# A change to a kernel

A Trainium2 kernel in raw Bass. Each change is traced through the code before it is run; then its result is given, and at the end why.

## The inputs

From the reference program:

~~~python
kernel_name = 'mk_seq_preln_d2_jaxref_r8_4417a1'
~~~

The reference program's inputs, by name, type and shape:

~~~text
L0_attn_x: float32 [2, 1024, 128]
L0_attn_ln1_g: float32 [2, 128]
L0_attn_ln1_b: float32 [2, 128]
L0_attn_ln2_g: float32 [2, 128]
L0_attn_ln2_b: float32 [2, 128]
L0_attn_wq: float32 [2, 128, 128]
L0_attn_bq: float32 [2, 128]
L0_attn_wk: float32 [2, 128, 128]
L0_attn_bk: float32 [2, 128]
L0_attn_wv: float32 [2, 128, 128]
L0_attn_bv: float32 [2, 128]
L0_attn_wo: float32 [2, 128, 128]
L0_attn_w1: float32 [2, 128, 512]
L0_attn_b1: float32 [2, 512]
L0_attn_w2: float32 [2, 512, 128]
L0_ffn_wqkv: float32 [2, 128, 1536]
L0_ffn_q_scale: float32 [2, 64]
L0_ffn_k_scale: float32 [2, 64]
L0_ffn_wo: float32 [2, 512, 128]
L0_ffn_ln_g: float32 [2, 128]
L0_ffn_ln_b: float32 [2, 128]
L0_ffn_w1: float32 [2, 128, 682]
L0_ffn_b1: float32 [2, 682]
L0_ffn_w2: float32 [2, 341, 128]
L0_ffn_b2: float32 [2, 128]
L1_attn_qkv_w: float32 [128, 384]
L1_attn_qkv_b: float32 [384]
L1_attn_rq_w: float32 [128, 32]
L1_attn_rq_b: float32 [32]
L1_attn_rkv_w: float32 [128, 64]
L1_attn_rkv_b: float32 [64]
L1_attn_rout_w: float32 [32, 128]
L1_attn_rout_b: float32 [128]
L1_attn_out_w: float32 [128, 128]
L1_attn_out_b: float32 [128]
L1_attn_gl_w: float32 [8, 1]
L1_attn_gr_w: float32 [8, 1]
L1_ffn_Wr: float32 [128, 64]
L1_ffn_br: float32 [64]
L1_ffn_Wup: float32 [64, 128, 32]
L1_ffn_bup: float32 [64, 32]
L1_ffn_Wgate: float32 [64, 128, 32]
L1_ffn_bgate: float32 [64, 32]
L1_ffn_Wdown: float32 [64, 32, 128]
L1_ffn_bdown: float32 [64, 128]
~~~

## The kernel

This version passes the check below. Parts that the changes do not touch are left out, as marked.

~~~python
from collections import namedtuple
from contextlib import ExitStack
import numpy as np
import concourse.bass as bass
from concourse import mybir
P = 128
T = 2048
SEQ = 1024
NB = T // SEQ
NT = T // P
TPS = SEQ // P
CH = 512
NCH = T // CH
# ... lines 14 to 23 left out
NGRP = T // GROUP
BUDGET = NGRP * 16
EBLK = E * EH // P
# ... lines 27 to 36 left out
def build(nc, a, out):
    ctx = ExitStack()
    with ctx, nc.allow_non_contiguous_dma(reason="biases as columns, one element per partition"):
        uses = {}
        def sb(name, shape, dt=F32, stack=ctx):
            uses[name] = uses.get(name, 0) + 1
            return stack.enter_context(nc.sbuf_tensor(name if uses[name] == 1 else f"{name}_{uses[name]}", shape, dt))
        groups = {}
        def sems(phase, names, stack=ctx):
            if (phase, stack) not in groups:
                groups[phase, stack] = [stack.enter_context(nc.semaphore(f"{phase}_{n}")) for n in names.split()]
            return groups[phase, stack]
# ... lines 49 to 62 left out
        psb = ctx.enter_context(nc.psum_tensor("psb", [P, 8, CH], F32))
        X = sb("X", [P, T])
        H = sb("H", [P, T])
        XL = sb("XL", [P, T])
# ... lines 67 to 73 left out
        bank = [psb[:, i, :] for i in range(8)]
        def cs(c):
            return slice(c * CH, (c + 1) * CH)
        loaded, turned, kept, made = sems("start", "loaded turned kept made")
# ... lines 78 to 109 left out
        def layer_norm(tag, src, dst, gain=None, bias=None, loads=None, shift=False, add=None, shifted=None, then=None):
            g = loaded, moved, centred, squared, held, var_rdy, std_rdy, inv, spread, scaled, normed = sems(
                f"norm{'even' if int(tag[1:]) % 2 == 0 else 'odd'}", "loaded moved centred squared held var_rdy std_rdy inv spread scaled normed")
            with ExitStack() as st:
                xc = sb(f"{tag}_xc", [P, T], stack=st)
                sq = sb(f"{tag}_sq", [P, T], stack=st)
                rstd = sb(f"{tag}_rstd", [P, NT], stack=st)
                with nc.Block() as block:
# ... lines 118 to 130 left out
                    def _(pe):
                        def deviate(c):
                            if add is not None:
                                pe.wait_ge(moved, c + 1)
                            if shift:
                                o = 1 if c * CH % SEQ == 0 else 0
                                pe.matmul(bank[c], centres[0][:], src[:, cs(c)], start=True, stop=False)
                                last = pe.matmul(psb[:, c, o:CH], centres[1][:], src[:, c * CH + o - 1:(c + 1) * CH - 1], start=False, stop=True)
# ... lines 139 to 146 left out
                        def distribute(c):
# ... lines 148 to 153 left out
                            last.then_inc(spread, 1)
# ... lines 155 to 176 left out
                    def _(act):
# ... lines 178 to 181 left out
                        def root(h):
                            act.wait_ge(var_rdy, 2 * h + 2)
                            act.activation(rstd[:, 8 * h:8 * h + 8], psb[:, 4 + h, 0:8], ACT.Sqrt, bias=eps[:, 0:1]).then_inc(std_rdy, 1)
# ... lines 185 to 190 left out
                        def finish(c):
                            act.wait_ge(scaled, c + 1)
                            act.activation(dst[:, cs(c)], dst[:, cs(c)], ACT.Identity, bias=bias).then_inc(normed, 1)
# ... lines 194 to 209 left out
                    def _(dve):
# ... lines 211 to 219 left out
                        def scale(c):
                            dve.wait_ge(spread, c + 1)
# ... lines 222 to 242 left out
        def project_add(tag, weights, sources, dst):
            g = summed, added = sems("project", "summed added")
            with nc.Block() as block:
                @block.tensor
                def _(pe):
                    for c in range(NCH):
                        for j, w in enumerate(weights):
                            last = pe.matmul(bank[c], w, sources[j][:, cs(c)], start=(j == 0), stop=(j == len(weights) - 1))
                        last.then_inc(summed, 1)
                @block.vector
                def _(dve):
                    for c in range(NCH):
                        dve.wait_ge(summed, c + 1)
                        dve.tensor_tensor(dst[:, cs(c)], dst[:, cs(c)], bank[c], ALU.add).then_inc(added, 1)
            clear(g)
        def full_attention(tag, QH, QL, KH, KL, V, scale, result, bias, loads):
            KB = SEQ // P
            units = [(n, h) for n in range(NT) for h in range(2)]
            NU = len(units)
            NP = 4
            g = (scored, maxed, negated, exped, inverted, scaled, turned, kept_a, kept_v, mixed, put_out, loaded) = sems(
                "full", "scored maxed negated exped inverted scaled turned kept_a kept_v mixed put_out loaded")
            with ExitStack() as st:
# ... lines 266 to 275 left out
                with nc.Block() as block:
# ... lines 277 to 280 left out
                    def _(pool):
                        for u in range(NU):
# ... lines 283 to 287 left out
                    def _(pe):
                        def scores(u):
# ... lines 290 to 293 left out
                            for i, (q, k) in enumerate(((QH, KH), (QH, KL), (QL, KH))):
                                for a2 in range(2):
                                    r = slice(64 * a2, 64 * a2 + 64)
                                    keys = slice(b * SEQ + a2 * CH, b * SEQ + (a2 + 1) * CH)
# ... lines 298 to 322 left out
                        for u in range(NU + 1):
                            if u + 2 < NU:
# ... lines 325 to 331 left out
                    def _(dve):
# ... lines 333 to 349 left out
                        def put(n):
                            dve.wait_ge(mixed, n + 1)
                            dve.tensor_scalar(result[:, n * P:(n + 1) * P], psb[:, 6 + n % 2, 0:P], bias, None, ALU.add).then_inc(put_out, 1)
                        top(0)
                        top(1)
                        for u in range(NU + 1):
                            if u < NU:
                                invert(u)
                            if u + 2 < NU:
# ... lines 359 to 365 left out
                    def _(act):
                        def exp(u):
# ... lines 368 to 372 left out
                            act.activation(pr[:, u % NP, :], sview(u), ACT.Exp, bias=nm[:, u % 2:u % 2 + 1], scale=scale,
# ... lines 374 to 380 left out
                        for u in range(NU + 1):
                            if u + 1 < NU:
# ... lines 383 to 386 left out
        def window_attention(tag, Q, K, V, VS, masks, prs, pt, scale, weights, dst):
# ... lines 388 to 391 left out
            g = (scored, maxed, negated, exped, inverted, scaled, turned, kept_a, kept_v, mixed, normed, summed, added) = sems(
                "windows", "scored maxed negated exped inverted scaled turned kept_a kept_v mixed normed summed added")
            with ExitStack() as st:
# ... lines 395 to 398 left out
                def first_token(n):
                    b, half, j = groups[n]
                    return b * SEQ + half * CH
                def sview(n):
                    return psb[:, 2 * (n % 2):2 * (n % 2) + 2, :].rearrange("p a (w n) -> p (a w) n", n=P)
                with nc.Block() as block:
# ... lines 405 to 412 left out
                    def _(pe):
# ... lines 414 to 441 left out
                        def mix(n):
# ... lines 443 to 448 left out
                            for w in range(HW):
                                tile, odd = divmod(t // 64 + w, 2)
# ... lines 451 to 455 left out
                        def project(c):
# ... lines 457 to 460 left out
                            last.then_inc(summed, 1)
# ... lines 462 to 476 left out
                    def _(dve):
# ... lines 478 to 494 left out
                        def put(n):
# ... lines 496 to 498 left out
                            dve.tensor_copy(Q[:, j, t:t + CH], bank[6 + n % 2]).then_inc(normed, 1)
                        def add(c):
                            dve.wait_ge(summed, c + 1)
# ... lines 502 to 519 left out
                    def _(act):
                        def exp(n):
# ... lines 522 to 526 left out
                            for w in range(HW):
                                last = act.activation(prs[n % NP][:, w, :], sview(n)[:, w, :], ACT.Exp, bias=nm[:, n % 2, w:w + 1], scale=scale,
# ... lines 529 to 542 left out
        def local_maxima(tag, Q, KM, masks, ends, first, MT):
            NG = 2 * NT
            g = scored, maxed, split, turned, moved, cleared = sems("maxima", "scored maxed split turned moved cleared")
            with ExitStack() as st:
# ... lines 547 to 554 left out
                with nc.Block() as block:
                    @block.tensor
                    def _(pe):
                        def turn(n, k):
                            pe.wait_ge(split, 5 * (n + 1))
# ... lines 560 to 566 left out
                        def scores(k):
                            n, half = divmod(k, 2)
                            b, t = divmod(n, TPS)
# ... lines 570 to 604 left out
                    def _(dve):
# ... lines 606 to 609 left out
                        for k in range(NG):
                            n, half = divmod(k, 2)
# ... lines 612 to 618 left out
                    def _(pool):
                        pool.memset(parts[:], 0.0).then_inc(cleared, 1)
                        pool.wait_ge(cleared, 1)
                        for n in range(NT):
                            step = chain(pool, split, 5 * n)
# ... lines 624 to 633 left out
        def local_attention(tag, K, QM, VM, MT, masks, minus, ident2, halves, scale, result, bias, acc):
            NG = 2 * NT
            NP = 2
            g = scored, exped, mixed, cleared, added, parted, joined, swapped, biased, inverted, normed = sems(
                "local", "scored exped mixed cleared added parted joined swapped biased inverted normed")
            with ExitStack() as st:
# ... lines 640 to 646 left out
                with nc.Block() as block:
                    @block.gpsimd
                    def _(pool):
                        pool.memset(acc, 0.0).then_inc(cleared, 1)
                        for n in range(NT):
# ... lines 652 to 655 left out
                            for i in range(2):
                                if n or i:
                                    pool.wait_ge(joined, 2 * n + i)
# ... lines 659 to 662 left out
                                pool.tensor_tensor(j[:, i, :], m[:, 0, :], m[:, 1, :], ALU.add).then_inc(joined, 1)
                    @block.tensor
                    def _(pe):
                        def scores(k, side):
                            n, half = divmod(k, 2)
                            b, t = divmod(n, TPS)
# ... lines 669 to 691 left out
                        def mix(k):
                            n, half = divmod(k, 2)
# ... lines 694 to 722 left out
                    def _(dve):
# ... lines 724 to 731 left out
                        def norm(n):
                            own, total = (both[:, n % 2, i, :] for i in range(2))
                            dve.wait_ge(joined, 2 * n + 2)
# ... lines 735 to 738 left out
                            dve.scalar_tensor_tensor(out=own, in0=sums[:], scalar=bias, in1=own, op0=ALU.mult, op1=ALU.add).then_inc(biased, 1)
# ... lines 740 to 764 left out
        mask = sb("F_mask", [P, 2, CH], BF16, stack=fst)
# ... lines 766 to 801 left out
        def shift_upper(act, src, dst, c):
            o = c * CH + (1 if c * CH % SEQ == 0 else 0)
            act.activation(dst[P // 2:P, o:(c + 1) * CH], src[P // 2:P, o - 1:(c + 1) * CH - 1], ACT.Copy)
        HEADS, DH = 2, 64
        with ExitStack() as st:
# ... lines 807 to 829 left out
            layer_norm("n0", X, H, loads=lambda sp, sem: issue(sp, sem, attention_weights(0) + [(rot[:], a["c_rot"])]))
            for l in range(LAYERS):
                with ExitStack() as sa:
                    QH = sb("A_QH", [P, HEADS, T], F32R, stack=sa)
                    QL = sb("A_QL", [P, HEADS, T], F32R, stack=sa)
                    KH = sb("A_KH", [P, HEADS, T], F32R, stack=sa)
                    KL = sb("A_KL", [P, HEADS, T], F32R, stack=sa)
                    V = sb("A_V", [P, NT * HEADS * DH], stack=sa)
                    att = sb("A_att", [P, T], stack=sa)
                    V3 = V[:, :].rearrange("p (g w) -> p g w", w=DH)
                    g = loaded, q_rdy, k_rdy, q_out, k_out, q_upper, k_upper, q_rest, k_rest, v_rdy, v_out = sems(
                        "A1", "loaded q_rdy k_rdy q_out k_out q_upper k_upper q_rest k_rest v_rdy v_out", st)
                    with ExitStack() as sc:
                        qf = sb("A_qf", [P, 2, CH], stack=sc)
                        kf = sb("A_kf", [P, 2, CH], stack=sc)
# ... lines 845 to 863 left out
                        def combine(dve, scale):
                            def rest(n):
                                c, h = divmod(n, 2)
                                dve.wait_ge(q_upper, n + 1)
                                dve.tensor_tensor(QL[:, h, cs(c)], qf[:, h, :], QH[:, h, cs(c)], ALU.subtract).then_inc(q_rest, 1)
                            for c in range(NCH):
                                o = (c * CH) % SEQ
                                for h in range(HEADS):
# ... lines 872 to 876 left out
                                    dve.scalar_tensor_tensor(out=qf[:, h, :], in0=bank[h], scalar=bq[:, h:h + 1],
                                                             in1=rot[:, o:o + CH], op0=ALU.add, op1=ALU.mult).then_inc(q_out, 1)
                                    dve.wait_ge(k_rdy, n + 1)
                                    dve.scalar_tensor_tensor(out=kf[:, h, :], in0=bank[2 + h], scalar=bk[:, h:h + 1],
                                                             in1=rot[:, o:o + CH], op0=ALU.add, op1=ALU.mult).then_inc(k_out, 1)
# ... lines 882 to 886 left out
                        def side(pool):
                            for n in range(2 * NCH):
                                c, h = divmod(n, 2)
# ... lines 890 to 906 left out
                        layer_norm("n1", H, XL, g1[:, 0:1], b1n[:, 0:1],
# ... lines 908 to 911 left out
                    project_add("A3", [wo[:]], [att], H)
                g = loaded, hid_rdy, sloped, sig_rdy, hid_out, sum_rdy, added, tabled = sems("A4", "loaded hid_rdy sloped sig_rdy hid_out sum_rdy added tabled", st)
                with ExitStack() as sa:
                    sg = sb("A_sg", [P, 2, CH], stack=sa)
                    hb = sb("A_hb", [P, 2, CH], stack=sa)
# ... lines 917 to 921 left out
                    def multiply(pe, ready, distribute):
                        def down(u):
                            c, j = divmod(u, 4)
# ... lines 925 to 927 left out
                        for u in range(4 * NCH):
                            c, j = divmod(u, 4)
# ... lines 930 to 939 left out
                    def activate(act, finish):
# ... lines 941 to 943 left out
                        for u in range(4 * NCH):
# ... lines 945 to 947 left out
                            act.activation(sg[:, u % 2, :], bank[u % 4], ACT.Sigmoid, bias=bhs[:, u % 4:u % 4 + 1],
# ... lines 949 to 951 left out
                    def combine(dve, scale):
                        dve.tensor_scalar(bhs[:], bh[:], 1.702, None, ALU.mult).then_inc(sloped, 1)
                        def add(c):
                            dve.wait_ge(sum_rdy, 4 * c + 4)
                            dve.tensor_tensor(H[:, cs(c)], H[:, cs(c)], bank[4 + c], ALU.add).then_inc(added, 1)
# ... lines 957 to 968 left out
                    layer_norm("n2", H, XL, g2[:, 0:1], b2n[:, 0:1],
# ... lines 970 to 974 left out
        with ExitStack() as st:
            layer_norm("n3", X, H, add=H, shifted=XL)
            for l in range(LAYERS):
                with ExitStack() as sa:
                    QT = sb("F_Q", [P, 4, T], stack=sa)
                    KT = sb("F_K", [P, 4, P + T], stack=sa)
                    V = sb("F_V", [P, NT, HEADS, DH], stack=sa)
                    VS = sb("F_VS", [P, NT, HEADS, DH], stack=sa)
                    g = (loaded, zeroed, staged, made, squared, v_kept, summed, rooted, inv, roped, unit, turned, q_kept, k_kept,
                         dstep, v_moved) = sems("F1", "loaded zeroed staged made squared v_kept summed rooted inv roped unit "
                                                "turned q_kept k_kept dstep v_moved", st)
                    with ExitStack() as sc, nc.Block() as block:
# ... lines 987 to 1005 left out
                        def _(pool):
# ... lines 1007 to 1010 left out
                            def finish(n, o, first):
                                pool.wait_ge(roped, n + 1)
                                pool.tensor_tensor(rs[:, o, :], rs[:, o, :], rc[:, o, :], ALU.add).then_inc(unit, 1)
                                pool.wait_ge(unit, 2 * n + 1)
                                pool.wait_ge(inv, n + 1)
                                pool.tensor_tensor(rs[:, o, :].rearrange("p (h d) -> p h d", d=DH), rs[:, o, :].rearrange("p (h d) -> p h d", d=DH),
                                                   rn[:, o, :].unsqueeze(2).broadcast_to([P, 2 * HEADS, DH]), ALU.mult).then_inc(unit, 1)
# ... lines 1018 to 1023 left out
                        def _(pe):
# ... lines 1025 to 1034 left out
                            def turn(n, o, first):
                                pe.wait_ge(unit, 2 * n + 2)
# ... lines 1037 to 1054 left out
                        def _(dve):
                            def rope(n, o, first):
                                dve.wait_ge(squared, n + 1)
                                if not first:
                                    dve.wait_ge(unit, 2 * n - 2)
# ... lines 1060 to 1068 left out
                                dve.tensor_scalar(rn[:, o, :], sums, 1e-24, None, ALU.max).then_inc(summed, 1)
# ... lines 1070 to 1082 left out
                        def _(act):
                            def stage(n, o):
                                act.activation(hst[:, o, :], hs[:, ds(n * P, P)], ACT.Copy).then_inc(staged, 1)
                            def tile(n, o, first, last):
                                act.wait_ge(made, n + 1)
                                if not first:
                                    act.wait_ge(summed, n - 1)
# ... lines 1090 to 1093 left out
                                act.wait_ge(summed, n + 1)
# ... lines 1095 to 1116 left out
                    window_attention("F2", QT, KT, V, VS, mask, [u.rearrange("p (w n) -> p w n", n=P) for u in (XL[:, 0:2 * CH], XL[:, 2 * CH:T])]
                                     + [raw[:, o, :, :].rearrange("p s (w n) -> p (s w) n", n=P) for o in range(2)],
                                     tab[:, :, :, :].rearrange("p o s (w n) -> p o (s w) n", n=P), 8.0,
                                     [F_wo[:, j, :] for j in range(4)], H)
                g = loaded, drawn, a_rdy, g_rdy, gelu_rdy, hid_out, sum_rdy, added, tabled = sems(
# ... lines 1122 to 1126 left out
                with ExitStack() as sa:
                    gl = sb("F_gl", [P, 2, CH], stack=sa)
                    hb = sb("F_hb", [P, 2, CH], stack=sa)
                    NJ = len(FFN_BLOCKS)
                    NU = NCH * NJ
# ... lines 1132 to 1135 left out
                    def side(pool):
# ... lines 1137 to 1139 left out
                        for c in range(NCH):
                            pool.wait_ge(added, c + 1)
                            shift_lower(pool, H, XL, c)
# ... lines 1143 to 1150 left out
                    def multiply(pe, ready, distribute):
                        def down(u):
                            c, j = divmod(u, NJ)
# ... lines 1154 to 1156 left out
                        for u in range(NU):
                            c, j = divmod(u, NJ)
# ... lines 1159 to 1169 left out
                        down(NU - 1)
# ... lines 1171 to 1173 left out
                    def activate(act, finish):
                        act.activation(warm[:], eps[:, 0:1], ACT.Gelu)
                        finish(0)
                        for u in range(NU):
# ... lines 1178 to 1182 left out
                            act.activation(gl[0:m, u % 2, :], psb[0:m, 2 * (u % 2), :], ACT.Gelu, bias=bag[0:m, 3 + j:4 + j]).then_inc(gelu_rdy, 1)
                            if u < 3:
                                finish(1 + u)
                            if more and u > NJ and u % NJ == 2:
                                act.wait_ge(added, u // NJ)
                                shift_upper(act, H, XL, u // NJ - 1)
                        if more:
                            act.wait_ge(added, NCH)
                            shift_upper(act, H, XL, NCH - 1)
                    def combine(dve, scale):
                        def add(c):
                            dve.wait_ge(sum_rdy, NJ * c + NJ)
                            dve.scalar_tensor_tensor(out=H[:, cs(c)], in0=bank[4 + c], scalar=bo[:, 0:1], in1=H[:, cs(c)],
                                                     op0=ALU.add, op1=ALU.add).then_inc(added, 1)
                            if more and c % 2 == 0:
                                dve.memset(XL[P // 2:P, c * CH:c * CH + 1], 0.0)
                        scale(2)
                        for u in range(NU):
# ... lines 1201 to 1213 left out
                    layer_norm("n4", H, XL, lg[:, 0:1], lb[:, 0:1], shift=True,
# ... lines 1215 to 1218 left out
        with ExitStack() as st:
# ... lines 1220 to 1232 left out
            LT = H
            LO = sb("G_LO4", [P, CH], stack=st)
# ... lines 1235 to 1248 left out
            with ExitStack() as sa:
                KN = sb("G_KN", [P, T], stack=sa)
                QM = sb("G_QM", [P, 4, T + P], stack=sa)
                bits = sb("G_bits", [P, 64 + 4 * WIDE + 256 + 256 + 128], BF16, stack=sa)
                sk = sa.enter_context(ExitStack())
                QN = sb("G_Q", [P, T], stack=sk)
                KM = sb("G_K", [P, 4, NB, P + SEQ], stack=sk)
                g = loaded, qk_rdy, q_out, k_out, v_rdy, v_out, masked = sems("G1", "loaded qk_rdy q_out k_out v_rdy v_out masked", st)
# ... lines 1257 to 1279 left out
                def combine(dve, scale):
# ... lines 1281 to 1283 left out
                    dve.memset(QM[:, :, T:T + P], 0.0)
                    dve.wait_ge(loaded, LOADED)
                    for c in range(NCH):
                        b, x = divmod(c * CH, SEQ)
# ... lines 1288 to 1291 left out
                        for h in range(4):
                            last = dve.tensor_scalar(KM[:, h, b, P + x:P + x + CH], KN[:, cs(c)], rows[:, h:h + 1], None, ALU.mult)
# ... lines 1294 to 1296 left out
                def activate(act, finish):
                    act.wait_ge(loaded, LOADED)
                    for c in range(NCH):
                        o = 3 * (c % 2)
                        act.wait_ge(qk_rdy, 2 * c + 1)
                        act.activation(QN[:, cs(c)], bank[o], ACT.Identity, bias=bqkv[:, 0:1]).then_inc(q_out, 1)
                        act.wait_ge(qk_rdy, 2 * c + 2)
                        act.activation(KN[:, cs(c)], bank[o + 1], ACT.Identity, bias=bqkv[:, 1:2]).then_inc(k_out, 1)
# ... lines 1305 to 1309 left out
                        act.activation(QM[:, 0, cs(c)], QN[:, cs(c)], ACT.Identity, scale=rows[:, 0:1])
                layer_norm("n5", X, XL, add=H, then=Stage(g, fetch, None, multiply, activate, combine))
# ... lines 1312 to 1317 left out
                acc = sb("G_acc", [P, 2, T], stack=sa)
# ... lines 1319 to 1321 left out
            g = (loaded, pooled, rq_rdy, proj, rq_out, keyed, valued, scored, maxed, split, turned, moved, rescored, exped, mixed,
                 inverted, normed, emptied) = sems(
                "G3", "loaded pooled rq_rdy proj rq_out keyed valued scored maxed split turned moved rescored exped mixed "
                "inverted normed emptied", st)
            with ExitStack() as sa, nc.Block() as block:
# ... lines 1327 to 1329 left out
                rq = sb("G_rq", [P, CH], stack=sa)
# ... lines 1331 to 1336 left out
                mt = sb("G_lmt", [P, CH], BF16, stack=sa)
                pr = sb("G_lpr", [P, 2, T], stack=sa)
                inv = sb("G_linv", [P, CH], stack=sa)
# ... lines 1340 to 1350 left out
                def _(dve):
# ... lines 1352 to 1371 left out
                    step = chain(dve, split)
# ... lines 1373 to 1376 left out
                    dve.tensor_copy(parts[:, :, 2, :], rest[:, 1, :, :]).then_inc(split, 1)
# ... lines 1378 to 1391 left out
                def _(pe):
# ... lines 1393 to 1423 left out
                    pe.wait_ge(split, 5)
# ... lines 1425 to 1452 left out
                def _(act):
                    act.wait_ge(rq_rdy, 1)
                    act.activation(rq[:], bank[4], ACT.Identity, bias=brq[:, 0:1]).then_inc(rq_out, 1)
# ... lines 1456 to 1459 left out
            g = rem_rdy, rem, gate_rdy, gate, diff, prod, mixd, out_rdy, added = sems("G4", "rem_rdy rem gate_rdy gate diff prod mixd out_rdy added", st)
            with ExitStack() as sa, nc.Block() as block:
                R = sb("G_R", [P, T], stack=sa)
                gt = sb("G_gt", [P, T], stack=sa)
                D = sb("G_D", [P, T], stack=sa)
                @block.tensor
                def _(pe):
# ... lines 1467 to 1474 left out
                    for c in range(NCH):
                        pe.wait_ge(rem, c + 1)
                        pe.matmul(bank[4 + c], GR[:], R[:, cs(c)], start=False, stop=True, skip_group_check=True).then_inc(gate_rdy, 1)
# ... lines 1478 to 1482 left out
                def _(act):
                    act.activation(warm[:], eps[:, 0:1], ACT.Sigmoid)
                    for c in range(NCH):
                        act.wait_ge(rem_rdy, c + 1)
                        act.activation(R[:, cs(c)], bank[c], ACT.Identity, bias=brout[:, 0:1]).then_inc(rem, 1)
                    for c in range(NCH):
                        act.wait_ge(gate_rdy, c + 1)
# ... lines 1490 to 1515 left out
        with ExitStack() as st:
# ... lines 1517 to 1521 left out
            bu, bg = (sb(f"M_{n}", [P, 3], stack=st) for n in ("bu", "bg"))
# ... lines 1523 to 1525 left out
            sel = sb("M_sel", [P, 2, P], stack=st)
            def up_weights(b, o):
                return [(wu[:, o, :].rearrange("p (e h) -> p e h", h=EH), a["L1_ffn_Wup"][ds(4 * b, 4)].rearrange("e d h -> d e h")),
                        (wg[:, o, :].rearrange("p (e h) -> p e h", h=EH), a["L1_ffn_Wgate"][ds(4 * b, 4)].rearrange("e d h -> d e h")),
                        (bu[:, o:o + 1], a["L1_ffn_bup"].rearrange("e (h o) -> (e h) o", o=1)[ds(b * P, P), :]),
                        (bg[:, o:o + 1], a["L1_ffn_bgate"].rearrange("e (h o) -> (e h) o", o=1)[ds(b * P, P), :])]
            def down_weights(b, o):
                return [(wd[:, o, :], a["L1_ffn_Wdown"][ds(4 * b, 4)].rearrange("e h d -> (e h) d")),
                        (sel[:, o, :], a["c_select"][:, ds(b * P, P)])]
            def issue(sp, sem, parts):
                for d, s in parts:
                    sp.dma_start(d, s).then_inc(sem, 16)
                return 16 * len(parts)
            layer_norm("n6", X, XL, loads=lambda sp, sem: issue(
                sp, sem, [(wr[:], a["L1_ffn_Wr"]), (br[:], a["L1_ffn_br"].rearrange("(o e) -> o e", o=1).broadcast_to([P, E])),
                          (qi[:], a["c_ranks"].rearrange("p (o n) -> p o n", o=2)), (tri[:], a["c_before"])] + up_weights(0, 0) + up_weights(1, 1)))
            hall = sb("M_hall", [P, EBLK * T], stack=st)
            SAB = sb("M_SAB", [P, 2, SEQ], stack=st)
# ... lines 1544 to 1552 stand in the diff
                k = p
                while k:
                    half_steps.append((p, k))
                    k //= 2
                p *= 2
            NHS = len(half_steps)
            ends_to = np.cumsum([0] + [int(k != p) for p, k in half_steps]).tolist()
            full_steps, k = [], SEQ // 2
            while k >= GROUP:
                full_steps.append(k)
                k //= 2
            def views(buf, p, k):
                if k == p:
                    v = buf.rearrange("p (b o k) -> p b o k", o=2, k=k)
                    return v[:, :, 0, :], v[:, :, 1, :], None
                v = buf.rearrange("p (b w) -> p b w", w=2 * p)
                m = v[:, :, k:2 * p - k].rearrange("p b (m o k) -> p b m o k", o=2, k=k)
                n = 2 * p // k
                e = buf.rearrange("p (b c k) -> p b c k", c=n, k=k)[:, :, 0:n:n - 1, :]
# ... lines 1572 to 1583 stand in the diff
                tied_b = sb("M_tied", [P, 2, P], BF16, stack=sa)
                onesb = sb("M_onesb", [P, 1], BF16, stack=sa)
                onesf = sb("M_onesf", [P, 1], stack=sa)
                fold = sb("M_fold", [P, P], stack=sa)
                carry = sb("M_carry", [P, P], stack=sa)
                m1 = sb("M_m1", [P, NT], stack=sa)
                G = sb("M_G", [P, NT], stack=sa)
                Gm = sb("M_Gm", [P, NT], stack=sa)
                Gc = sb("M_Gc", [P, NT], stack=sa)
# ... lines 1593 to 1604 stand in the diff
                def _(pe):
                    def unit(u):
                        b, c = divmod(u, NCH)
                        k = pair_bank[u]
                        if c == 0 and b >= 2:
                            pe.wait_ge(load[b % 3], (b // 3 + (b % 3 == 2)) * NL * 16)
                        if ahead[u] is not None:
                            pe.wait_ge(silu, ahead[u] + 1)
                        elif u == 1:
                            pe.wait_ge(soft, 3)
                        elif u:
# ... lines 1616 to 1622 stand in the diff
                            last = pe.matmul(psb[:, h, t * E:(t + 1) * E], XL[:, (h * TPS + t) * P:(h * TPS + t + 1) * P], wr[:], start=True, stop=True)
                        last.then_inc(logit, 1)
                    unit(0)
                    unit(1)
                    for h in range(2):
                        pe.wait_ge(scored, h + 1)
# ... lines 1629 to 1643 stand in the diff
                            pe.matmul(psb[:, 3, n:n + 1], less_b[:, m % 2, n * P:(n + 1) * P], onesb[:], start=(m == 0 and n == 1), stop=False,
                                      skip_group_check=True)
# ... lines 1646 to 1651 stand in the diff
                    def idle_products(n):
                        for _ in range(n):
                            pe.matmul(bank[1], fold[:], XL[:, 0:CH], start=True, stop=True)
                    pe.wait_ge(rstep, 7)
                    pe.matmul(psb[:, 0, 2:3], fold[:], need[:, 3:4], start=True, stop=True).then_inc(folded, 1)
                    idle_products(2)
                    pe.wait_ge(rstep, 10)
                    pe.matmul(psb[:, 0, 4:5], fold[:], need[:, 5:6], start=True, stop=False)
                    pe.matmul(psb[:, 0, 4:5], carry[:], need[:, 6:7], start=False, stop=True).then_inc(folded, 1)
                    idle_products(6)
                    pe.wait_ge(loaded, 16 * 5)
                    for c in range(NCH):
                        pe.wait_ge(chosen, c // 2 + 1)
                        pe.matmul(bank[4 + c], bd[:], FSF[:, cs(c)], start=True, stop=True, skip_group_check=True).then_inc(based, 1)
                @block.scalar
                def _(act):
                    def unit(u):
# ... lines 1669 to 1674 stand in the diff
                    halves = [psb[0:E, 2 + 2 * h:4 + 2 * h, :].rearrange("p a n -> p (a n)") for h in range(2)]
                    unit(0)
                    act.wait_ge(turned, 1)
                    act.activation(SAB[0:E, 0, :], halves[0], ACT.Copy).then_inc(lower, 1)
                    act.activation(ST[0:E, :], halves[0], ACT.Copy).then_inc(kept, 1)
                    unit(1)
                    act.wait_ge(upper, 1)
                    act.activation(ST[E:P, :], halves[1], ACT.Copy).then_inc(kept, 1)
                    unit(2)
                    for i, (p, k) in enumerate(half_steps):
                        _, _, e = views(SAB[:, i % 2, :], p, k)
                        _, _, d = views(SAB[:, 1 - i % 2, :], p, k)
                        if e is not None:
                            act.wait_ge(compared, 2 * i)
                            if ends_to[i]:
                                act.wait_ge(ended, ends_to[i])
                            act.activation(d, e, ACT.Copy).then_inc(ended, 1)
                        unit(i + 3)
                    for u in range(NHS + 3, NU):
                        unit(u)
                    for c in range(NCH):
                        act.wait_ge(chosen, c // 2 + 1)
                        act.activation(FS2[0:E, cs(c)], FSF[:, cs(c)], ACT.Copy).then_inc(split, 1)
                @block.gpsimd
                def _(pool):
                    pool.memset(onesf[:], 1.0)
                    pool.memset(onesb[:], 1.0)
                    pool.memset(tiny[:], 1e-6)
                    step = chain(pool, built)
                    step(pool.memset(carry[:], 0.0))
                    for r in range(2):
                        rows = slice(r * E, (r + 1) * E)
# ... lines 1707 to 1717 stand in the diff
                                                 op0=ALU.add, op1=ALU.mult).then_inc(gated, 1)
                    halves = [lg[:, h * TPS:(h + 1) * TPS, :] for h in range(2)]
                    tops = [m1[:, h * TPS:(h + 1) * TPS] for h in range(2)]
                    spreads = [t.unsqueeze(2).broadcast_to([P, TPS, E]) for t in tops]
                    step = chain(dve, soft)
                    for h in range(2):
                        dve.wait_ge(logit, h + 1)
                        step(dve.tensor_tensor(halves[h], psb[:, h, :].rearrange("p (t e) -> p t e", e=E),
                                               br[:, :].unsqueeze(1).broadcast_to([P, TPS, E]), ALU.add))
                        step(dve.tensor_reduce(tops[h], halves[h], AX, ALU.max))
                        dve.tensor_tensor(halves[h], halves[h], spreads[h], ALU.subtract).then_inc(shifted, 1)
                    for h in range(2):
                        dve.wait_ge(exped, h + 1)
                        step(dve.tensor_reduce(tops[h], halves[h], AX, ALU.add))
                        step(dve.reciprocal(tops[h], tops[h]))
                        dve.tensor_tensor(halves[h], halves[h], spreads[h], ALU.mult).then_inc(scored, 1)
                    dve.wait_ge(turned, 2)
                    dve.tensor_scalar(SAB[E:P, 0, :], psb[0:E, 4:6, :].rearrange("p a n -> p (a n)"), -1.0, None, ALU.mult).then_inc(upper, 1)
                    dve.wait_ge(lower, 1)
                    dve.wait_ge(upper, 1)
                    for i, (p, k) in enumerate(half_steps):
                        lo, hi, _ = views(SAB[:, i % 2, :], p, k)
                        dlo, dhi, _ = views(SAB[:, 1 - i % 2, :], p, k)
                        if i:
                            dve.wait_ge(compared, 2 * i)
                        if ends_to[i]:
                            dve.wait_ge(ended, ends_to[i])
                        dve.tensor_tensor(dlo, lo, hi, ALU.max).then_inc(compared, 1)
                        dve.tensor_tensor(dhi, lo, hi, ALU.min).then_inc(compared, 1)
                        unit(i)
                    step = chain(dve, compared, 2 * NHS)
                    dve.wait_ge(compared, 2 * NHS)
                    dve.wait_ge(ended, ends_to[NHS])
                    step(dve.tensor_scalar(FAB[0:E, 0, :], SAB[E:P, NHS % 2, :], -1.0, None, ALU.mult))
                    unit(NHS)
                    dve.tensor_tensor(FAB[0:E, 1, :], SAB[0:E, NHS % 2, :], FAB[0:E, 0, :], ALU.max)
                    step(dve.tensor_tensor(FAB[E:P, 1, :], SAB[0:E, NHS % 2, :], FAB[0:E, 0, :], ALU.min))
                    for i, k in enumerate(full_steps):
                        lo, hi, _ = views(FAB[:, 1 - i % 2, :], k, k)
                        dlo, dhi, _ = views(FAB[:, i % 2, :], k, k)
                        unit(LATE + i)
                        dve.tensor_tensor(dlo, lo, hi, ALU.max)
                        step(dve.tensor_tensor(dhi, lo, hi, ALU.min))
                    ranked = FAB[:, 1 - len(full_steps) % 2, :].rearrange("p (q n) -> p q n", n=GROUP)
                    dve.tensor_reduce(G[:], ranked, AX, ALU.add).then_inc(summed, 1)
                    dve.wait_ge(summed, 1)
                    for h in range(2):
                        for o in range(2):
                            last = dve.tensor_copy(Gc[o * E:(o + 1) * E, h * TPS:(h + 1) * TPS],
# ... lines 1767 to 1773 stand in the diff
                    for m in range(NT):
                        if m >= 2:
                            dve.wait_ge(counted, m - 1)
                        s = Gc[:, m:m + 1]
# ... lines 1778 to 1785 stand in the diff
                    w1, w2, w3 = (FAB[:, i, :] for i in range(3))
                    step(dve.tensor_tensor(picks[:], psb[:, 3, 0:NT], fewer[:], ALU.subtract))
                    step(dve.tensor_tensor(picks[:], picks[:], qi[:, 1, :], ALU.is_lt))
                    step(dve.tensor_reduce(need[:, 0:1], picks[:], AX, ALU.add))
                    dve.wait_ge(folded, 1)
                    step(dve.tensor_copy(need[:, 1:2], psb[:, 0, 0:1]))
                    step(dve.scalar_tensor_tensor(out=picks[:], in0=qi[:, 0, :], scalar=need[:, 1:2], in1=Gm[:], op0=ALU.is_equal, op1=ALU.mult))
                    step(dve.tensor_scalar(need[:, 2:3], need[:, 1:2], 0.0, BIG, ALU.is_equal, ALU.mult))
                    step(dve.tensor_reduce(need[:, 3:4], picks[:], AX, ALU.add))
                    dve.wait_ge(folded, 2)
                    step(dve.tensor_tensor(need[:, 4:5], need[:, 2:3], psb[:, 0, 2:3], ALU.add))
# ... lines 1797 to 1802 stand in the diff
                                                  op0=ALU.mult, op1=ALU.subtract))
                    step(dve.scalar_tensor_tensor(out=w3, in0=w3, scalar=need[:, 0:1], in1=w2, op0=ALU.is_le, op1=ALU.mult))
                    step(dve.tensor_tensor(w1, w1, w3, ALU.add))
                    for h in range(2):
                        r = slice(h * E, (h + 1) * E)
                        dve.tensor_tensor(FSF[:, h * SEQ:(h + 1) * SEQ], w1[r, :], ST[r, :], ALU.mult).then_inc(chosen, 1)
                    for c in range(NCH):
                        dve.wait_ge(split, c + 1)
                        if c % 2 == 0:
                            dve.wait_ge(chosen, c // 2 + 1)
                        dve.tensor_tensor(FS2[E:P, cs(c)], FSF[:, cs(c)], FS2[0:E, cs(c)], ALU.subtract)
            clear(g)
            NL = 2
            g = (load0, load1, picked, fs_rdy, hid, down_n, totalled, guarded, inverted, normed, added, built) = sems(
                "M3", "load0 load1 picked fs_rdy hid down_n totalled guarded inverted normed added built", st)
            PART = T // EBLK // 2
            load = (load0, load1)
            with ExitStack() as sa, nc.Block() as block:
                selr = sb("M_selr", [P, 2, P], F32R, stack=sa)
                hb = sb("M_hb", [P, 2, CH], stack=sa)
# ... lines 1823 to 1866 left out
                def _(act):
# ... lines 1868 to 1874 left out
                    for c in range(NCH):
                        act.wait_ge(totalled, c + 1)
                        act.activation(den[:, cs(c)], bank[2 + c % 2], ACT.Identity, bias=tiny[:, 0:1]).then_inc(guarded, 1)
# ... lines 1878 to 1880 left out
                def _(dve):
                    def pair(i, first):
                        for o in range(2):
                            for c in range(NCH):
# ... lines 1885 to 1888 left out
                                dve.tensor_tensor(hb[:, c % 2, :], hall[:, ds((2 * i + o) * T + c * CH, CH)], bank[c % 2],
# ... lines 1890 to 1900 left out
                    for c in range(NCH):
                        dve.wait_ge(down_n, EBLK * NCH - NCH + c + 1)
                        dve.tensor_tensor(H[:, cs(c)], bank[4 + c], den[:, cs(c)], ALU.mult).then_inc(normed, 1)
                        if c:
                            dve.wait_ge(normed, c)
                            dve.tensor_tensor(X[:, cs(c - 1)], X[:, cs(c - 1)], H[:, cs(c - 1)], ALU.add).then_inc(added, 1)
                    dve.wait_ge(normed, NCH)
                    dve.tensor_tensor(X[:, cs(NCH - 1)], X[:, cs(NCH - 1)], H[:, cs(NCH - 1)], ALU.add).then_inc(added, 1)
            clear(g)
        g = turned, kept, stored = sems("end", "turned kept stored")
# ... lines 1911 to 1931 left out
def constants():
# ... lines 1933 to 1940 left out
    c["c_rot"] = np.ascontiguousarray(np.tile(rot, (1, 2)).T)
# ... lines 1942 to 2008 left out
~~~

## The check

Each version is built for the chip and then run in the instruction-level simulator with its race detector on. The run must end, and the outputs must be finite and agree with the reference within bounds. A version can fail by a data race, a semaphore race, a deadlock, NaN or inf, wrong values, a read of memory that it has not written, or a refusal by the build. The simulator fills memory that was never written with NaN and refuses most reads of bytes that still belong to an earlier tile. The race detector takes semaphore waits and drains, with what follows from them, as order. Queue order serves between TensorE's matmuls and transposes, except in the row-tile case below; on another engine it does not order a compute instruction's write after an earlier compute instruction's read, whatever the distance. It also counts as data races, when nothing orders them, two engines on one PSUM bank and 32-partition quadrant, reads included; two matmuls from different row tiles of one tiling mode into one bank and quadrant; and two Pool instructions in which different Q7 cores both read or both write the same 16 partitions, the cores being counted from each operand's start partition. A wait on an engine's compute instruction covers its earlier compute instructions. Most reads of SBUF or PSUM bytes last written under another tensor's name are refused, padding included.

## Change 1, to the kernel above

~~~diff
--- before.py
+++ after.py
@@ -1544,9 +1544,9 @@
             FSF = SAB[0:E, :, :].rearrange("p a n -> p (a n)")
             FS2 = sb("M_FS2", [P, T], F32R, stack=st)
             g = (loaded, load0, load1, load2, up_rdy, gate_rdy, silu, gated, built, logit, soft, shifted, exped, scored, turned, lower, upper, kept,
-                 compared, ended, summed, spread, less, tied, counted, rstep, folded, chosen, split, based) = sems(
+                 compared, ended, summed, spread, less, tied, counted, rstep, folded, chosen, split, based, copied, joined) = sems(
                 "M0", "loaded load0 load1 load2 up_rdy gate_rdy silu gated built logit soft shifted exped scored turned lower upper kept "
-                "compared ended summed spread less tied counted rstep folded chosen split based", st)
+                "compared ended summed spread less tied counted rstep folded chosen split based copied joined", st)
             load = (load0, load1, load2)
             half_steps, p = [], 1
             while p < SEQ:
@@ -1572,12 +1572,16 @@
                 return m[:, :, :, 0, :], m[:, :, :, 1, :], e
             NL = 4
             NU = EBLK * NCH
+            TAIL = 5
+            SLOTS = 12
             LATE = NHS + 1
-            pair_bank = [(6, 0, 2, 4)[u % 4] if u < NU - 1 else 0 for u in range(NU)]
+            FIRST = NU - 17
+            pair_bank = [(6, 0, 2, 4)[u % 4] if u < NU - TAIL else 0 for u in range(NU)]
             ahead = [max([v for v in range(u) if pair_bank[v] == pair_bank[u]], default=None) for u in range(NU)]
             with ExitStack() as sa, nc.Block() as block:
                 ST = sb("M_ST", [P, SEQ], stack=sa)
                 FAB = sb("M_FAB", [P, 3, SEQ], stack=sa)
+                raw_gates = sb("M_gates", [P, SLOTS - 6, CH], stack=sa)
                 lg = FAB[:, 2, :].rearrange("p (t e) -> p t e", e=E)
                 Gb = psb[:, 4:8, :].rearrange("p a n -> p (a n)")
                 less_b = SAB[:, :, :].rearrange("p a n -> p (a n)").bitcast(BF16).rearrange("p (a n) -> p a n", a=2)
@@ -1593,12 +1597,25 @@
                 fewer = sb("M_fewer", [P, NT], stack=sa)
                 picks = sb("M_picks", [P, NT], stack=sa)
                 need = sb("M_need", [P, 8], stack=sa)
+                def hall_of(u):
+                    b, c = divmod(u, NCH)
+                    return hall[:, b * T + c * CH:b * T + (c + 1) * CH]
+                def late_gate(u):
+                    i = u - FIRST
+                    k = i % SLOTS
+                    if k < 4:
+                        return H[:, cs(k)]
+                    return FAB[:, 2, cs(k - 4)] if k < 6 else raw_gates[:, k - 6, :]
+                def wait_read(engine, n):
+                    engine.wait_ge(gated, min(n, FIRST))
+                    if n > FIRST:
+                        engine.wait_ge(copied, n - FIRST)
                 @block.sync
                 def _(sp):
                     issue(sp, load[2], up_weights(2, 2))
                     issue(sp, loaded, [(bd[:], a["L1_ffn_bdown"])] + down_weights(0, 0) + down_weights(1, 1))
                     for b in range(3, EBLK):
-                        sp.wait_ge(gated, (b - 2) * NCH)
+                        wait_read(sp, (b - 2) * NCH)
                         issue(sp, load[b % 3], up_weights(b, b % 3))
                     sp.wait_ge(loaded, 16 * 5)
                 @block.tensor
@@ -1616,7 +1633,7 @@
                             pe.wait_ge(kept, u - 1)
                         pe.matmul(bank[k], wu[:, b % 3, :], XL[:, cs(c)], start=True, stop=True).then_inc(up_rdy, 1)
                         if ahead[u] is not None:
-                            pe.wait_ge(gated, ahead[u] + 1)
+                            wait_read(pe, ahead[u] + 1)
                         pe.matmul(bank[k + 1], wg[:, b % 3, :], XL[:, cs(c)], start=True, stop=True).then_inc(gate_rdy, 1)
                     for h in range(2):
                         for t in range(TPS):
@@ -1629,15 +1646,14 @@
                         for t in range(TPS):
                             last = pe.transpose(psb[0:E, 2 + 2 * h + t // 4, (t % 4) * P:(t % 4 + 1) * P], lg[:, h * TPS + t, :], ident[:])
                         last.then_inc(turned, 1)
-                    for u in range(2, NU - 1):
+                    for u in range(2, NU - TAIL):
                         unit(u)
-                    pe.wait_ge(gated, NU - 3)
+                    wait_read(pe, NU - TAIL)
                     pe.wait_ge(summed, 2)
                     for n in range(NT):
                         last = pe.transpose(Gb[:, n * P:(n + 1) * P], Gc[:, n:n + 1].broadcast_to([P, P]), ident[:])
                     last.then_inc(spread, 1)
-                    unit(NU - 1)
-                    pe.wait_ge(gated, NU - 1)
+                    unit(NU - TAIL)
                     for m in range(NT):
                         pe.wait_ge(less, m + 1)
                         for n in range(m + 1, NT):
@@ -1646,6 +1662,9 @@
                         pe.wait_ge(tied, m + 1)
                         pe.matmul(psb[:, 3, m:m + 1], tied_b[:, m % 2, :], onesb[:], start=False, stop=(m == NT - 1),
                                   skip_group_check=True).then_inc(counted, 1)
+                        if 1 <= m < TAIL:
+                            unit(NU - TAIL + m)
+                    wait_read(pe, NU)
                     pe.wait_ge(built, 6)
                     pe.wait_ge(rstep, 3)
                     pe.matmul(psb[:, 0, 0:1], fold[:], need[:, 0:1], start=True, stop=True).then_inc(folded, 1)
@@ -1669,6 +1688,11 @@
                         b, c = divmod(u, NCH)
                         act.wait_ge(up_rdy, u + 1)
                         act.activation(hall[:, b * T + c * CH:b * T + (c + 1) * CH], bank[pair_bank[u]], ACT.Silu, bias=bu[:, b % 3:b % 3 + 1]).then_inc(silu, 1)
+                        if u >= FIRST:
+                            act.wait_ge(gate_rdy, u + 1)
+                            if u - FIRST >= SLOTS:
+                                act.wait_ge(joined, u - FIRST - SLOTS + 1)
+                            act.activation(late_gate(u), bank[pair_bank[u] + 1], ACT.Identity, bias=bg[:, b % 3:b % 3 + 1]).then_inc(copied, 1)
                     for h in range(2):
                         act.wait_ge(shifted, h + 1)
                         act.activation(lg[:, h * TPS:(h + 1) * TPS, :], lg[:, h * TPS:(h + 1) * TPS, :], ACT.Exp).then_inc(exped, 1)
@@ -1707,11 +1731,18 @@
                         for h in range(2):
                             step(pool.tensor_copy(fold[rows, h * E:(h + 1) * E], ident[rows, rows]))
                     pool.tensor_copy(carry[0:E, E:P], ident[0:E, 0:E]).then_inc(built, 1)
+                    pool.wait_ge(spread, 1)
+                    for u in range(FIRST, NU):
+                        pool.wait_ge(copied, u - FIRST + 1)
+                        pool.tensor_tensor(hall_of(u), hall_of(u), late_gate(u), ALU.mult).then_inc(joined, 1)
+                    pool.wait_ge(joined, NU - FIRST)
                 @block.vector
                 def _(dve):
                     def unit(u):
-                        b, c = divmod(u, NCH)
-                        h = hall[:, b * T + c * CH:b * T + (c + 1) * CH]
+                        if u >= FIRST:
+                            return
+                        b = u // NCH
+                        h = hall_of(u)
                         dve.wait_ge(silu, u + 1)
                         dve.wait_ge(gate_rdy, u + 1)
                         dve.scalar_tensor_tensor(out=h, in0=bank[pair_bank[u] + 1], scalar=bg[:, b % 3:b % 3 + 1], in1=h,
@@ -1767,7 +1798,7 @@
                                                    G[h * E:(h + 1) * E, :].rearrange("p (m o) -> p m o", o=2)[:, :, o])
                     last.then_inc(summed, 1)
                     dve.tensor_reduce(Gm[:], ranked, AX, ALU.min)
-                    for u in range(LATE + len(full_steps), NU - 1):
+                    for u in range(LATE + len(full_steps), FIRST):
                         unit(u)
                     dve.wait_ge(built, 6)
                     dve.wait_ge(spread, 1)
@@ -1778,8 +1809,6 @@
                         dve.tensor_scalar(less_b[:, m % 2, m * P:T], Gb[:, m * P:T], s, None, ALU.is_le, ALU.add, accum_out=fewer[:, m:m + 1]).then_inc(less, 1)
                         dve.scalar_tensor_tensor(out=tied_b[:, m % 2, :], in0=Gb[:, m * P:(m + 1) * P], scalar=s, in1=tri[:],
                                                  op0=ALU.is_equal, op1=ALU.mult).then_inc(tied, 1)
-                        if m == 0:
-                            unit(NU - 1)
                     dve.wait_ge(less, NT)
                     dve.wait_ge(counted, NT)
                     step = chain(dve, rstep)
@@ -1797,6 +1826,7 @@
                     dve.wait_ge(kept, 2)
                     step(dve.tensor_scalar(w2, ST[:, :], need[:, 4:5], None, ALU.is_equal, ALU.add, accum_out=need[:, 6:7]))
                     step(dve.tensor_scalar(w1, ST[:, :], need[:, 4:5], None, ALU.is_gt, ALU.add, accum_out=need[:, 5:6]))
+                    dve.wait_ge(joined, NU - FIRST)
                     step(dve.tensor_tensor_scan(w3, onesf[:, 0:1].broadcast_to([P, SEQ]), w2, 0.0, ALU.mult, ALU.add))
                     dve.wait_ge(folded, 3)
                     step(dve.scalar_tensor_tensor(out=need[:, 0:1], in0=need[:, 1:2], scalar=float(GROUP), in1=psb[:, 0, 4:5],
~~~

### Trace

1. Hunks in order.
 - The M0 group gains `copied` and `joined`, appended at the end of both tuple and string.
 - `TAIL = 5`, `SLOTS = 12`, `FIRST = NU - 17`; `pair_bank` is now 0 for the last five units; `raw_gates` is a new [P, 6, 512] F32 tile.
 - `hall_of`, `late_gate` and `wait_read` are added. `late_gate` uses H, FAB[:, 2] and `raw_gates`. The sync queue uses `wait_read`.
 - PE: gate waits go through `wait_read`; the spread transposes come after units up to NU-6; unit NU-5 follows them; four units sit inside the count loop; `wait_read(pe, NU)` follows it.
 - ACT: units from FIRST on also copy the gate with its bias, incrementing `copied`.
 - Pool: waits `spread`, then 17 multiplies on `joined`.
 - DVE: units from FIRST on return at once, the late unit in the count loop is gone, and a `joined` wait stands before the scan.

2. Constants. The halves ST[0:E] and ST[E:P] give E = 64. Four experts fill 128 rows, so EBLK = 16 and NU = 64. `half_steps` has 1+2+...+10 = 55 entries, so NHS = 55 and LATE = 56. G is [P, 16] over 1024, so GROUP = 64 and there are 4 full steps. FIRST = 47 and NU-TAIL = 59. `pair_bank` cycles 6,0,2,4 through u = 58 (58%4 = 2, bank 2), then is 0 for 59..63. `ahead[59]` is 57, `ahead[60]` is 59.

3. Does any consumer still want `gated` above 47? DVE increments it for u = 0..46 only. `engine.wait_ge(gated, min(n, FIRST))` caps it; the direct waits on NU-3 and NU-1 were removed. The cap closes this.

4. Are weight slots overwritten early? For b = 15 the sync queue asks for 52: gated >= 47 and copied >= 5, so units 47..51 are copied. Block 12, the old owner of slot 0, is units 48..51. ACT copies unit 51 after its silu and after `act.wait_ge(gate_rdy, u + 1)`, so both matmuls and both bias reads are finished. b = 14 asks for 48: copied >= 1, and block 11 ends at 47. b = 13 asks for gated 44. All three are exact.

5. PSUM reuse through the handover. Unit 47 has ahead 43, gated 44. Unit 50 has ahead 46, gated 47. Unit 51 has ahead 47: silu >= 48 guards its up bank, copied >= 1 its gate bank. Unit 58 has ahead 54, copied >= 8. Before the spread, `wait_read(pe, NU - TAIL)` is 59: copied >= 12, so units 47..58 have been read by ACT. Banks 4..7 (units 55, 56) and 2..3 (unit 58) are idle when Gb and the counts take them.

6. Tail units. Unit 59 waits silu 58 and copied 11, and writes banks 0 and 1. Unit 60, inside m = 1, waits silu 60 before bank 0 and copied 13 before bank 1. Unit 63 waits silu 63 and copied 16. The count group is open in bank 3 with `start=(m == 0 and n == 1)`; a start in banks 0 or 1 clears only its own 2 KiB bank, as the Trainium skill's PSUM page states, so the counts survive. DVE meanwhile reads only 4..7. `wait_read(pe, NU)` gives copied 17 before `psb[:, 0, 0:1]` and the idle products in bank 1 are written.

7. Could a cycle exist? At ACT iteration 44 unit 47 needs gate_rdy 48, which needs gated 44 from DVE step 43; ACT has already posted its `ended` for that step. Iteration 47 (unit 50) needs gated 47 from DVE step 46, likewise reachable. ACT unit 58 has index 11 and no `joined` wait, so copied reaches 12 without Pool. PE then needs only summed 2, from DVE, which has no `joined` wait before that. After spread, Pool takes index 0 and joined becomes 1. ACT unit 59 asks joined >= 1 and unit 63 asks 5; Pool's own demands are for smaller indices already copied. PE stalled at m = 1 waits on ACT and Pool, neither of which waits on `counted`. DVE's joined >= 17 comes after counted 16, by which time PE has issued all units. ACT waits `chosen` only after unit 63. No ring closes.

8. Slot reuse. Index 12 (u = 59) uses k = 0, H[:, 0:512], last read by Pool at index 0; joined >= 1 covers it. Index 16 (u = 63) uses k = 4, FAB[:, 2, 0:512]; joined >= 5 covers index 4. The Pool increment fires when all eight cores have finished.

9. FAB[:, 2] is also `lg` and `w3`. ACT first writes it as a gate slot at u = 51. The readers of `lg` are the PE transposes; DVE waits `turned` 2 before `upper`, and ACT waited `upper` before the second ST copy. The full steps use FAB rows 0 and 1 only. `w3` is first written by the scan, directly after `dve.wait_ge(joined, NU - FIRST)`; `w2` and `w1` before it are rows 1 and 0. The wait orders all copies and all Pool reads.

10. H. No printed M0 line reads or writes H, and M3 writes it before reading. Norm n6 works on X and XL in its own block. Lines 1517 to 1525 are partly left out, so an alias into H cannot be ruled out from them; nothing printed suggests one.

11. Pool operands. `hall_of(u)` and `late_gate(u)` are F32 SBUF tiles over 128 partitions, with no PSUM. ACT writes the silu in `hall` and then the gate; `copied` covers both. Each core touches the same 16 partitions in every multiply. The fold copies that start at partition 64 map cores differently, but each is inside `step`, which waits for it; the final carry copy starts at partition 0. The arithmetic is silu times (gate + bg), the same product as before.

12. Did the removed DVE units carry order for something else? less_b overwrites SAB: ACT's last reads are covered by `dve.wait_ge(ended, ends_to[NHS])`. Gb reads follow spread. Reads of ST follow kept 2. FSF overwrites less_b after counted 16. The `step` calls around the vanished units still wait on their own. Reads of bank 3 come after counted, and ACT's read of bank 3 precedes spread. Each has its own wait.

13. Space in bytes per partition, from printed or implied shapes. X, H, XL 24576; hall 131072; SAB 8192; FS2 8192; ST 4096; FAB 12288; `raw_gates` 12288. Small M0 tiles: tied 512, fold and carry 1024, six [P, 16] tiles 384, need and ones about 40. The M weights, by shape guess, are wu and wg 3072, wd 1024, sel 1024, tri and bd 1024, wr and br 512, the rest about 150. The sum is about 209470 against about 208 KiB. Left: about 3.4 KB for the constants of lines 67 to 73, such as ident and centres at 512 each. It is tight but plausibly fits; the declarations are unseen.

14. Weighing. Every cross-engine edge that the moved gate read creates has a wait with the right number. The riskiest new access is the scan's write of `w3` over gate slots 4 and 5, closed by `dve.wait_ge(joined, NU - FIRST)`. Remaining risk: the 12 KiB tile near the space limit, and an unseen alias of H. The forecast is a pass.

Verdict before the run: it passes the check (chance of passing: 84 in 100).

### Result

The version passed the check. It also gave the right result on a Trainium2 chip.

## Why change 1 passed

A near version failed with a data race:

~~~text
PsumBankConflict: PSUM bank conflict (core 0): PE WRITE(psb) and the earlier Activation READ(psb) both use PSUM bank 0, partitions 0-31, and nothing orders them: the earlier instruction is Activation instruction #1042 and engine PE is only synchronized with Activation instructions through #1041.
Prior Instruction I-14882 : ACT Activation wait:S[M0_up_rdy]>=64 out=[dt.float32@M_hall_set+32256:[[32768, 128], [1, 512]]] in=[dt.float32@psb_set:[[4096, 128], [1, 512]], dt.float32@M_bu_set:[[3, 128], [1, 1]], 1, 0] func=ActivationFunctionType.Silu  update:S[M0_silu]++1
[cut]
~~~

From that version to this one:

~~~diff
--- before.py
+++ after.py
@@ -1665,4 +1665,5 @@
                         if 1 <= m < TAIL:
                             unit(NU - TAIL + m)
+                    wait_read(pe, NU)
                     pe.wait_ge(built, 6)
                     pe.wait_ge(rstep, 3)
~~~

The easiest place to break is PSUM bank 0 after the count loop. Units 59 to 63 all have `pair_bank` 0, and the next PE write there is `pe.matmul(psb[:, 0, 0:1], fold[:], ...)`. Of ACT's work, PE's unit 63 itself waits only for silu 63 and copied 16, which is unit 62. `wait_read(pe, NU)` asks for gated 47 and copied 17. ACT's 17th copy follows its silu of unit 63, and by the stated check rule a wait on an instruction covers the earlier ones. Banks 0 and 1 are then both read.

The near version lacks exactly that line. Its message names an ACT Silu waiting `up_rdy>=64`, writing at offset 32256 = 63 * 512, so unit 63, and a PE write to bank 0; PE was ordered only through #1041, likely the copy of unit 62. The PE write is likely the first fold matmul. `rstep` 3 does not help, because DVE no longer touches unit 63 and waits for `joined` only after `folded` 2. Before the change DVE ran `unit(NU - 1)` at m == 0, ahead of its next `less`, so PE's `less` waits covered both reads.

The rule that two engines may not use one bank and quadrant unordered is in the message and on the PSUM skill page.

The trace in hindsight. The forecast was right. Step 6 decided it: copied 17 before the fold matmul. Step 14 ranked the `w3` write as riskiest, while the near run broke at bank 0.

Step 9, "The readers of `lg` are the PE transposes", is false: DVE's softmax operations and ACT's Exp read it too, all before the transposes through `scored`. Step 10, "No printed M0 line reads or writes H", is false: `late_gate` returns `H[:, cs(k)]`, written by ACT and read by Pool inside M0.

Step 11 relied on `chain`, whose body is left out; step 10 left an alias of H open; step 13 guessed shapes, and its 209470 adds up. The build and run settle the space and show no fault from the alias or the chain.

To carry over. When a PSUM reader moves from one engine to another, check the next writer of that bank after the last unit: its wait must reach the new reader's last read, since order once carried by the old reader's later semaphores is gone.
